# A change to a kernel

A Trainium2 kernel in Tile. Each change is traced through the code before it is run; then its result is given, and at the end why.

## The inputs

From the reference program:

~~~python
kernel_name = 'mk_gnn_preln_d2_gnn_r8_d3d61d'
~~~

The reference program's inputs, by name, type and shape:

~~~text
x: float32 [1250, 1024]
src: int32 [20000]
dst: int32 [20000]
edge_weight: float32 [20000]
L0_gnn_wenc: float32 [500, 1024]
L0_gnn_benc: float32 [500]
L0_gnn_wdec: float32 [1024, 500]
L0_gnn_bdec: float32 [1024]
L0_gnn_conv_weight: float32 [500, 500]
L0_gnn_lin_weight: float32 [500, 500]
L1_gnn_W: float32 [1024, 1024]
L1_gnn_b: float32 [1024]
~~~

## The kernel

This version passes the check below. Parts that the changes do not touch are left out, as marked.

~~~python
from contextlib import ExitStack
import concourse.bass as bass
import concourse.tile as tile
from concourse import mybir
from concourse.masks import make_identity
from concourse._compat import with_exitstack
F32 = mybir.dt.float32
FR = mybir.dt.float32r
F16 = mybir.dt.float16
BF16 = mybir.dt.bfloat16
I32 = mybir.dt.int32
AF = mybir.ActivationFunctionType
OP = mybir.AluOpType
AX = mybir.AxisListType
P = 128
EPS = 1e-5
MAGIC = 1.5 * 2.0**23
N_BIG = 18
N_MID = 14
WARM = 22
@with_exitstack
def kernel_body(
# ... lines 23 to 37 left out
):
    nc = tc.nc
    N, D = x.shape
    E = src.shape[0]
    EMB = conv.shape[0]
    T = 125
    NT = N // T
    KD = D // P
    EC = EMB // T
    CH = 2 * T
    NCH = N // CH
    HALF = D // 2
    GS = 5
    NG = N // GS
    NB = NG // T
    GRAN = 8
    WIN = P
    NW = (E - WIN) // GRAN + 1
    NS = E // GRAN
    PB = 5
    APARTS = ((0, 4), (4, 4), (8, 2))
    ctx.enter_context(tc.manual_schedule())
    const = ctx.enter_context(tc.tile_pool(name="const", bufs=1))
    mem = ctx.enter_context(tc.tile_pool(name="mem", bufs=1))
    small = ctx.enter_context(tc.tile_pool(name="small", bufs=4))
    dram = ctx.enter_context(tc.tile_pool(name="dram", bufs=1, space=bass.MemoryType.DRAM))
    ps_acc = ctx.enter_context(tc.tile_pool(name="ps_acc", bufs=4, space=bass.MemoryType.PSUM))
    ps_t = ctx.enter_context(tc.tile_pool(name="ps_t", bufs=2, space=bass.MemoryType.PSUM))
    ps_oh = ctx.enter_context(tc.tile_pool(name="ps_oh", bufs=2, space=bass.MemoryType.PSUM))
    class Slots:
        def __init__(self, tag, n):
            self.tag = tag
            self.free = list(range(n))
            self.of = {}
        def tile(self, shape, dtype, name):
            i = self.free.pop(0)
            t = mem.tile(shape, dtype, tag=f"{self.tag}{i}", name=name)
            self.of[name] = i
            return t
        def give(self, *names):
            for name in names:
                self.free.append(self.of.pop(name))
    big = Slots("big", N_BIG)
    mid = Slots("mid", N_MID)
    win = dram.tile([NW, 3, WIN], F32, name="win")
    x1_d = dram.tile([NT, P, D], F32, name="x1_d")
    c_d = dram.tile([NT, P, N], BF16, name="c_d")
    dinv_d = dram.tile([N], F32, name="dinv_d")
    def move(dst_, src_):
        n = dst_.shape[0]
        m = n - n % 16
        nc.sync.dma_start(dst_[:m], src_[:m])
        if m < n:
            nc.sync.dma_start(dst_[m:], src_[m:])
# ... lines 92 to 94 left out
    def rows(a, t):
        return a[: min(P, N - t * T)]
    def load_x(t):
        xs[t] = mid.tile([P, D], F32, f"x{t}")
        move(rows(xs[t], t), rows(x[t * T :, :], t))
    load_x(0)
    load_x(1)
    wencf = [mid.tile([P, 2, EMB], F32, f"wencf{j}") for j in range(KD // 2)]
    for j, f in enumerate(wencf):
        nc.sync.dma_start(f, wenc_v[:, 2 * j : 2 * j + 2, :])
    benc_sb = const.tile([T, EC], F32, name="benc_sb")
    nc.sync.dma_start(benc_sb, benc)
    dsb = const.tile([T, NS // T, GRAN], I32, name="dsb")
# ... lines 108 to 115 left out
    half_neg = const.tile([P, NT], F32, name="half_neg")
    nc.vector.memset(half_neg, -0.5)
    table = const.tile([P, 1], F32, name="table")
    nc.scalar.activation(table, half_neg[:, 0:1], AF.Sigmoid)
    idle = const.tile([P, 512], BF16, name="idle")
    nc.vector.memset(idle, 0.0)
    warm = ps_oh.tile([P, 512], F32, tag="poh", name="warm")
    for _ in range(WARM):
        nc.tensor.matmul(warm, idle[:, :P], idle, start=True, stop=True)
    ident = const.tile([P, P], F32, name="ident")
    make_identity(nc, ident)
    ident_b = const.tile([P, P], BF16, name="ident_b")
    nc.vector.tensor_copy(ident_b, ident)
    ones_b = const.tile([P, 1], BF16, name="ones_b")
    nc.vector.memset(ones_b, 1.0)
    ones_f = const.tile([P, 1], F32, name="ones_f")
    nc.vector.memset(ones_f, 1.0)
    ints = mid.tile([P, 512], I32, "ints")
    nc.gpsimd.iota(ints[:, :NG], pattern=[[GS, NG]], base=0, channel_multiplier=0)
    thr = const.tile([P, NG], F16, name="thr")
    nc.vector.tensor_copy(thr, ints[:, :NG])
    nc.gpsimd.iota(ints[:, NG : NG + P], pattern=[[1, P]], base=0, channel_multiplier=0)
    cols = const.tile([P, P], BF16, name="cols")
    nc.vector.tensor_copy(cols, ints[:, NG : NG + P])
    nc.gpsimd.iota(
        ints[:T, NG + P : NG + P + NB], pattern=[[GS * T, NB]], base=0, channel_multiplier=GS
    )
    base_f = const.tile([T, NB], F32, name="base_f")
    nc.vector.tensor_copy(base_f, ints[:T, NG + P : NG + P + NB])
    mid.give("ints")
    def stats(xt, mv):
        st = small.tile([T, 2, 6], F32, name="st")
        for i in range(2):
            nc.vector.bn_stats(st[:, i, :], xt[:T, i * HALF : (i + 1) * HALF])
        nc.vector.bn_aggr(mv, st)
    def root(mv, rs):
        ve = small.tile([T, 1], F32, name="ve")
        nc.vector.tensor_scalar_add(ve, mv[:, 1:2], EPS)
        nc.gpsimd.tensor_tensor(rs[:, 0:1], ve, half_neg[:T, 0:1], op=OP.pow)
    def shift(mv, rs):
        nc.vector.scalar_tensor_tensor(
            rs[:, 1:2], mv[:, 0:1], -1.0, rs[:, 0:1], op0=OP.mult, op1=OP.mult
        )
    def relu(to, xt, rs):
        nc.scalar.activation(to, xt, AF.Relu, bias=rs[:, 1:2], scale=rs[:, 0:1])
    def half_transposed(t, q, pool=ps_t, tag="pt"):
        hi, lo = hn[t // 2]
        at = slice(t % 2 * T, (t % 2 + 1) * T)
        p = pool.tile([P, 512], F32, tag=tag, name="pt")[:, : 4 * T].rearrange("p (k n) -> p k n", k=4)
        for k in range(4):
            kk = 4 * q + k
            nc.tensor.transpose(p[:, k, :], xs[t][:T, kk * P : (kk + 1) * P], ident[:T, :T])
        ks = slice(4 * q, 4 * q + 4)
        nc.scalar.copy(hi[:, ks, at], p)
        nc.vector.tensor_sub(lo[:, ks, at], p, hi[:, ks, at])
    hn = {}
    def begin_chunk(c):
        hn[c] = tuple(big.tile([P, KD, CH], FR, f"hn{s}{c}") for s in "hl")
    norms = {}
    def row_stats(t):
        norms[t] = tuple(small.tile([T, 2], F32, name=n) for n in ("mv", "rs"))
        stats(xs[t], norms[t][0])
        root(*norms[t])
    def normed(t):
        shift(*norms[t])
        relu(xs[t][:T], xs[t][:T], norms[t][1])
    wenc.extend(big.tile([P, 2, 2, EMB], FR, f"wenc{j}") for j in range(KD // 2))
    def high_wenc(j):
        nc.scalar.copy(wenc[j][:, 0], wencf[j])
    def low_wenc(j, low=nc.vector):
        low.tensor_sub(wenc[j][:, 1], wencf[j], wenc[j][:, 0])
        mid.give(f"wencf{j}")
# ... lines 188 to 201 left out
    high_wenc(2)
    low_wenc(2, nc.gpsimd)
    row_stats(2)
    high_wenc(3)
    low_wenc(3)
    def pairs(ap):
        names = "abcdef"[: len(ap.shape) - 1]
        return ap.rearrange(f"{' '.join(names)} (y z) -> {' '.join(names)} y z", z=2)
    PARTS = ((0, 0), (0, 1), (1, 0))
    def product(p, terms):
        for part, (i, j) in enumerate(PARTS):
            for n, (left, right) in enumerate(terms):
                nc.tensor.matmul(
                    p, left[i], right[j],
                    start=(part == 0 and n == 0), stop=(part == 2 and n == len(terms) - 1),
                )
    edges = {}
    def edge_starts():
        smp = const.tile([T, NS // T, 2], F16, name="smp")
# ... lines 221 to 223 left out
        for h in range(2):
            c = big.tile([T, nj, NG], BF16, f"cmp{h}")
# ... lines 226 to 229 left out
            )
            both.append(c)
        c, half = both[0], nj // 2
        nc.vector.tensor_add(c, c, both[1])
        nc.vector.tensor_add(c[:, :half], c[:, :half], c[:, half:])
        edges["below"] = c
    def edge_rows():
        c = edges["below"]
        half = c.shape[1] // 2
        ps = ps_t.tile([P, 512], F32, tag="pt", name="pstart")
        for b in range(NB):
            for j in range(half):
                nc.tensor.matmul(
                    ps[:T, b : b + 1], c[:, j, b * T : (b + 1) * T], ones_b[:T],
                    start=(j == 0), stop=(j == half - 1),
                )
        big.give("cmp0", "cmp1")
        sf = const.tile([T, NB], F32, name="sf")
        row = const.tile([T, NB], I32, name="row")
        nc.vector.tensor_scalar(sf, ps[:T, :NB], -1.0, 0.0, op0=OP.add, op1=OP.max)
        nc.vector.tensor_scalar(row, sf, float(NW - 1), None, op0=OP.min)
        edges["row"] = row
    def edge_gather():
        row = edges["row"]
        ed = big.tile([T, NB, 3, WIN], F32, "ed")
        for b in range(NB):
            nc.gpsimd.indirect_dma_start(
                out=ed[:, b].rearrange("p f e -> p (f e)"), out_offset=None,
                in_=win.rearrange("r f e -> r (f e)"),
                in_offset=bass.IndirectOffsetOnAxis(ap=row[:, b : b + 1], axis=0),
            )
        edges["ed"] = ed
    def edge_fields():
        ed = edges["ed"]
        wk = big.tile([T, 7, NB, WIN], F32, "wk")
        sf, df, dd, m, a, key, r = (wk[:, i] for i in range(7))
        f5 = mid.tile([T, NB, 5, WIN], BF16, "f5")
        nc.vector.tensor_copy(sf, ed[:, :, 0, :].bitcast(I32))
        nc.vector.tensor_copy(df, ed[:, :, 1, :].bitcast(I32))
        nc.vector.tensor_tensor(
            dd, df, base_f.unsqueeze(2).to_broadcast([T, NB, WIN]), op=OP.subtract
        )
        nc.vector.tensor_scalar(m, dd, 0.0, None, op0=OP.is_ge)
        hit = edges["hits"] = const.tile([T, 1], F32, name="hit")
        nc.vector.scalar_tensor_tensor(
            m.rearrange("p b e -> p (b e)"), dd.rearrange("p b e -> p (b e)"), float(GS),
            m.rearrange("p b e -> p (b e)"), op0=OP.is_lt, op1=OP.mult, accum_out=hit,
        )
        nc.vector.tensor_scalar(a, sf, 1.0 / T, -0.496, op0=OP.mult, op1=OP.add)
        nc.vector.tensor_scalar(a, a, MAGIC, None, op0=OP.add)
        nc.vector.tensor_scalar(a, a, -MAGIC, None, op0=OP.add)
        nc.vector.scalar_tensor_tensor(f5[:, :, 0, :], a, -float(T), sf, op0=OP.mult, op1=OP.add)
        nc.vector.scalar_tensor_tensor(key, a, float(GS), dd, op0=OP.mult, op1=OP.add)
        nc.vector.scalar_tensor_tensor(key, key, 1.0, m, op0=OP.add, op1=OP.mult)
        nc.vector.tensor_scalar(f5[:, :, 1, :], key, -1.0, None, op0=OP.add)
        w = ed[:, :, 2, :]
        nc.vector.tensor_copy(f5[:, :, 2, :], w)
        nc.vector.tensor_sub(r, w, f5[:, :, 2, :])
        nc.vector.tensor_copy(f5[:, :, 3, :], r)
        nc.vector.tensor_sub(f5[:, :, 4, :], r, f5[:, :, 3, :])
        edges["f5"] = f5
        big.give("ed", "wk")
    def edge_columns():
        f5 = edges["f5"]
        eb = const.tile([P, NG, 2], BF16, name="eb")
        ed4 = mid.tile([P, NG * 8], BF16, "ed4")
        ek = ed4[:, : NG * 2].rearrange("p (g z) -> p g z", z=2)
        ew = ed4[:, NG * 2 :].rearrange("p (g q z) -> p g q z", q=3, z=2)
        for b in range(NB):
            p = ps_t.tile([P, 5, T + 1], BF16, tag="pt", name=f"pe{b}")
            for f in range(5):
                nc.tensor.transpose(p[:, f, :T], f5[:, b, f, :], ident_b[:T, :T])
            gs = slice(b * T, (b + 1) * T)
            nc.vector.tensor_copy(eb[:, gs], p[:, 0, :T].unsqueeze(2).to_broadcast([P, T, 2]))
            nc.vector.tensor_copy(ek[:, gs], p[:, 1, :T].unsqueeze(2).to_broadcast([P, T, 2]))
            for q in range(3):
                nc.vector.tensor_copy(
                    ew[:, gs, q], p[:, 2 + q, :T].unsqueeze(2).to_broadcast([P, T, 2])
                )
        edges.update(eb=eb, ek=ek, ew=ew)
        mid.give("f5")
    def edge_count():
        hp = ps_t.tile([P, 4, T], F32, tag="pt", name="hp")
        nc.tensor.matmul(hp[:1, 0, 0:1], edges["hits"], ones_f[:T], start=True, stop=True)
        hit_i = const.tile([1, 1], I32, name="hit_i")
        nc.vector.tensor_copy(hit_i, hp[:1, 0, 0:1])
        edges["hit"] = hit_i
    A = {}
    C = {}
    degp = const.tile([T, NT, NT], F32, name="degp")
    M = GS * NT
    STEPS = CH // (PB * GS)
    built = []
    def one_hots(n):
        gs = slice(n * PB, (n + 1) * PB)
        eb, ek, ew = edges["eb"], edges["ek"], edges["ew"]
        t = mid.tile([P, PB * (P + 4 * M)], BF16, f"oh{n}")
        bo = t[:, : PB * P].rearrange("p (g b) -> p g b", g=PB)
# ... lines 328 to 336 left out
        nc.vector.tensor_tensor(
            pairs(mv[:, :, 1:4, :]),
            pairs(mv[:, :, 0, :]).unsqueeze(2).to_broadcast([P, PB, 3, M // 2, 2]),
            ew[:, gs].unsqueeze(3).to_broadcast([P, PB, 3, M // 2, 2]), op=OP.mult,
        )
        built.append((n, bo, mv))
    def adjacency():
        n, bo, mv = built.pop(0)
        c, i = divmod(n, STEPS)
        if i == 0:
            A[c] = [big.tile([T, 2, m, CH], FR, f"A{c}_{q}") for q, (_, m) in enumerate(APARTS)]
        p = ps_oh.tile([P, 512], F32, tag="poh", name="poh")[:, : PB * 2 * M].rearrange(
            "p (g m) -> p g m", g=PB
        )
        for g in range(PB):
            left = bo[:, g, :]
            nc.tensor.matmul(
                p[:, g, :], left, mv[:, g, 0:2, :].rearrange("p q m -> p (q m)"),
                start=True, stop=False,
            )
            nc.tensor.matmul(p[:, g, M:], left, mv[:, g, 2, :], start=False, stop=False)
            nc.tensor.matmul(p[:, g, M:], left, mv[:, g, 3, :], start=False, stop=True)
        mid.give(f"oh{n}")
        v = p.rearrange("p g (w a d) -> p w a g d", w=2, d=GS)
# ... lines 361 to 365 left out
        ]
        for whole, hi, lo in parts:
            nc.scalar.copy(hi, whole)
        per = T // (PB * GS)
        j, k = divmod(n, per)
        if k == 0:
            C[j] = mid.tile([P, NT, T], BF16, f"cnt{j}")
# ... lines 373 to 375 left out
        )
        for whole, hi, lo in parts:
            nc.vector.tensor_sub(lo, whole, hi)
        if k == per - 1:
            nc.vector.tensor_add(C[j][:T, j, :], C[j][:T, j, :], ident_b[:T, :T])
            nc.vector.tensor_reduce(degp[:, :, j], C[j][:T], AX.X, OP.add)
            move(c_d[:, :, j * T : (j + 1) * T].rearrange("a p d -> p a d"), C[j])
            mid.give(f"cnt{j}")
    todo = list(range(NG // PB))
    owed = [0.0]
    def edge_work(n):
        owed[0] += n
        while owed[0] >= 1 - 1e-6 and (todo or built):
            owed[0] -= 1
            if todo:
                one_hots(todo.pop(0))
            if len(built) > 2 or not todo:
                adjacency()
    hT = {}
    def encoded(c, ec, p):
        hf = mid.tile([T, CH], F32, f"hf{c}_{ec}")
        nc.scalar.activation(
            hf, p[:T, :CH], AF.Sigmoid, bias=benc_sb[:, ec : ec + 1], scale=1.0
        )
        nc.scalar.copy(hT[c][:, 0, ec, :], hf)
        nc.vector.tensor_sub(hT[c][:, 1, ec, :], hf, hT[c][:, 0, ec, :])
        mid.give(f"hf{c}_{ec}")
    def encode(c, between):
        hi, lo = hn[c]
        hT[c] = big.tile([T, 2, EC, CH], FR, f"hT{c}")
        def left(k, ec, s):
            return wenc[k // 2][:, s, k % 2, ec * T : (ec + 1) * T]
        if c == 0:
            ps = [ps_acc.tile([P, 512], F32, tag="acc", name="penc") for _ in range(EC)]
            for k in range(KD):
                for ec in range(EC):
                    for n, (i, j) in enumerate(PARTS):
                        nc.tensor.matmul(
                            ps[ec][:T, :CH], left(k, ec, i), (hi, lo)[j][:, k, :],
                            start=(k == 0 and n == 0), stop=(k == KD - 1 and n == 2),
                        )
                between(k)
            for ec in range(EC):
                encoded(c, ec, ps[ec])
        else:
            for ec in range(EC):
                p = ps_acc.tile([P, 512], F32, tag="acc", name="penc")
                product(
                    p[:T, :CH],
                    [([left(k, ec, s) for s in range(2)], (hi[:, k, :], lo[:, k, :])) for k in range(KD)],
                )
                encoded(c, ec, p)
                between(ec)
        big.give(f"hnh{c}", f"hnl{c}")
    staged = {}
    def load(n, view, name, extra=None):
        f = mid.tile([P, 1024], F32, f"{name}f")
        size = 1
        for w in view.shape[1:]:
            size *= w
        fv = f[:n, :size]
        if len(view.shape) == 3:
            fv = fv.rearrange("p (a b) -> p a b", a=view.shape[1])
        move(fv, view)
        if extra is not None:
            nc.sync.dma_start(f[n : n + 1, :size], extra.rearrange("(a b) -> a b", a=1))
            n += 1
        staged[name] = (f[:n, :size], n, size)
    def split(name, low):
        f, n, size = staged.pop(name)
        w = big.tile([n, 2, size], FR, name)
        nc.scalar.copy(w[:, 0], f)
        low.tensor_sub(w[:, 1], f, w[:, 0])
        mid.give(f"{name}f")
        return w
    def load_square(ap, name):
        v = ap.rearrange("(k p) e -> p k e", p=T)
        for j in range(2):
            load(T, v[:, 2 * j : 2 * j + 2, :], f"{name}{j}")
    def split_square(name):
        ws = [split(f"{name}{j}", nc.gpsimd) for j in range(2)]
        return lambda k, s: ws[k // 2][:, s, (k % 2) * EMB : (k % 2 + 1) * EMB]
    hl = {}
    h2 = {}
    def linear(c, lin, between):
        hl[c] = mid.tile([T, EC, CH], F32, f"hl{c}")
        for ec in range(EC):
            es = slice(ec * T, (ec + 1) * T)
            p = ps_acc.tile([P, 512], F32, tag="acc", name="plin")
            product(
                p[:T, :CH],
                [
                    ([lin(k, s)[:, es] for s in range(2)], [hT[c][:, s, k, :] for s in range(2)])
                    for k in range(EC)
                ],
            )
            nc.scalar.copy(hl[c][:, ec, :], p[:T, :CH])
            between()
    def convolve(c, cv, between):
        h2[c] = big.tile([T, 2, 2, EMB], FR, f"h2_{c}")
        for i in range(2):
            p = ps_acc.tile([P, 512], F32, tag="acc", name="pconv")
# ... lines 478 to 486 left out
            nc.vector.tensor_sub(h2[c][:, 1, i, :], p[:T, :EMB], h2[c][:, 0, i, :])
            between()
        big.give(f"hT{c}")
    aggT = {}
    def aggregate(c, between):
        agg = aggT[c] = big.tile([T + 1, 2, EC, CH], FR, f"agg{c}")
        nc.gpsimd.memset(agg[96:, 0, 0, :].bitcast(F32), 1.0)
        nc.gpsimd.memset(agg[96:, 1, 0, :].bitcast(F32), 0.0)
        for ec in range(EC):
            es = slice(ec * T, (ec + 1) * T)
            p = ps_acc.tile([P, 512], F32, tag="acc", name="pagg")
            terms = []
            for (a0, n), t in zip(APARTS, A[c]):
                for a in range(n):
                    s_ = a0 + a
                    terms.append(
                        (
                            [h2[s_ // 2][:, s, s_ % 2, es] for s in range(2)],
                            [t[:, s, a, :] for s in range(2)],
                        )
                    )
            product(p[:T, :CH], terms)
            h = hl[c][:, ec, :]
            nc.vector.tensor_add(h, h, p[:T, :CH])
            nc.scalar.copy(agg[:T, 0, ec], h)
            nc.vector.tensor_sub(agg[:T, 1, ec], h, agg[:T, 0, ec])
            between()
        big.give(*(f"A{c}_{i}" for i in range(len(APARTS))))
        mid.give(f"hl{c}")
    begin_chunk(1)
    cv = lin = None
    for c in range(NCH):
        def between_first(k):
            if k == 0:
                normed(2)
                row_stats(3)
            elif k == 2:
                normed(3)
            elif k == 4:
                half_transposed(2, 0)
                half_transposed(2, 1)
            elif k == 6:
                half_transposed(3, 0)
                half_transposed(3, 1)
                mid.give("x2", "x3")
                row_stats(4)
            elif k == 7:
                normed(4)
                row_stats(5)
        def between(ec):
            t = 2 * c + 2
            if t < NT:
                if ec == 0:
                    begin_chunk(c + 1)
                    half_transposed(t, 0)
                    half_transposed(t, 1)
                    normed(t + 1)
                elif ec == 1:
                    half_transposed(t + 1, 0)
                elif ec == 2:
                    half_transposed(t + 1, 1)
                    mid.give(f"x{t}", f"x{t + 1}")
                    if t + 2 < NT:
                        row_stats(t + 2)
                elif t + 2 < NT:
                    normed(t + 2)
                    row_stats(t + 3)
            if (c, ec) == (1, 0):
                load_x(6)
                load_x(7)
            elif (c, ec) == (1, 1):
                edge_starts()
                load_x(8)
                load_x(9)
            elif (c, ec) == (1, 3):
                edge_rows()
                edge_gather()
            elif (c, ec) == (2, 2):
                edge_fields()
            elif (c, ec) == (3, 0):
                edge_columns()
                load_square(linT, "lin")
            elif (c, ec) == (3, 3):
                edge_count()
            elif (c, ec) == (4, 0):
                load_square(conv, "conv")
            elif (c, ec) == (4, 1):
                parts["lin"] = split_square("lin")
            if (c, ec) > (3, 0):
                edge_work(10 / 7)
        parts = {}
        if c == 0:
            encode(c, between_first)
        else:
            encode(c, between)
    lin = parts["lin"]
    big.give(*(f"wenc{j}" for j in range(KD // 2)))
    for c in range(NCH):
        linear(c, lin, lambda: edge_work(0.5))
        if c == 1:
            cv = split_square("conv")
    big.give("lin0", "lin1")
    for c in range(NCH):
        convolve(c, cv, lambda: edge_work(1))
    big.give("conv0", "conv1")
    wdec_v = wdecT.rearrange("(k p) e -> p k e", p=T)
    wdec = []
    for c in range(NCH):
        aggregate(c, lambda: edge_work(22 / 16))
        if c == 1:
            load(T, wdec_v[:, 0, :], "wdec0", bdec)
            load(T, wdec_v[:, 1, :], "wdec1")
        elif c == 2:
            load(T, wdec_v[:, 2, :], "wdec2")
            load(T, wdec_v[:, 3, :], "wdec3")
            load_x(0)
        elif c == 3:
            wdec.extend(split(f"wdec{k}", nc.gpsimd) for k in range(EC))
            load_x(1)
    big.give(*(f"h2_{c}" for c in range(NCH)))
    mid.give("ed4")
    dinv = const.tile([T, NT], F32, name="dinv")
    deg = const.tile([T, NT], F32, name="deg")
    nc.vector.tensor_reduce(deg, degp, AX.X, OP.add)
    nc.gpsimd.tensor_tensor(dinv, deg, half_neg[:T], op=OP.pow)
    nc.sync.dma_start(dinv_d.rearrange("(t p) -> p t", p=T), dinv)
    CPARTS = ((0, 4), (4, 4), (8, 2))
    ct, cr = {}, {}
    sc = const.tile([T, NT], F32, name="sc")
    def load_counts(c):
        for t in (2 * c, 2 * c + 1):
            cr[t] = mid.tile([P, N], BF16, f"cr{t}")
            move(cr[t], c_d[t])
    def begin_counts(c):
        ct[c] = [mid.tile([T, m, CH], FR, f"ct{c}_{q}") for q, (_, m) in enumerate(CPARTS)]
    def counts(c, n):
        i, q = divmod(n, 3)
        t = 2 * c + i
        k0, m = CPARTS[q]
        p = ps_t.tile([P, 4, 2 * T], BF16, tag="pt", name="pct")
        for k in range(m):
            nc.tensor.transpose(
                p[:T, k, :T], cr[t][:T, (k0 + k) * T : (k0 + k + 1) * T], ident_b[:T, :T]
            )
        nc.scalar.copy(ct[c][q][:, :, i * T : (i + 1) * T], p[:T, :m, :T])
    def bias_factor(t):
        sp = small.tile([T, 2], F32, name="sp")
        for q in range(2):
            junk = mid.tile([T, N // 2], F32, f"junk{t}_{q}")
            nc.vector.scalar_tensor_tensor(
                junk, cr[t][:T, q * (N // 2) : (q + 1) * (N // 2)], 1.0, dinv_b[q],
                op0=OP.mult, op1=OP.mult, accum_out=sp[:, q : q + 1],
            )
            mid.give(f"junk{t}_{q}")
        mid.give(f"cr{t}")
        nc.vector.tensor_add(sc[:, t : t + 1], sp[:, 0:1], sp[:, 1:2])
        nc.vector.tensor_scalar(
            sc[:, t : t + 1], sc[:, t : t + 1], dinv[:, t : t + 1], None, op0=OP.mult
        )
    rs2 = const.tile([T, NT, 2], F32, name="rs2")
    y, yf, w1 = {}, {}, []
    w1_v = w1T.rearrange("(k p) e -> p k e", p=P)
    b1_sb = mid.tile([T, D], F32, "b1")
    dinv_b = [mid.tile([T, N // 2], F32, f"dinv_b{q}") for q in range(2)]
    def low_of_y(t):
        nc.vector.tensor_sub(y[t][:, 1], yf[t], y[t][:, 0])
        mid.give(f"yf{t}")
    for t in range(NT):
# ... lines 655 to 657 left out
        for half in range(2):
            cs = slice(half * HALF, (half + 1) * HALF)
            p = ps_acc.tile([P, 512], F32, tag="acc", name="pdec")
            terms = []
            for k in range(EC):
                r = T + (k == 0)
                terms.append(
                    (
                        [aggT[c][:r, s, k, ns] for s in range(2)],
# ... lines 667 to 673 left out
        mv = small.tile([T, 2], F32, name="mv")
# ... lines 675 to 680 left out
        shift(mv, rs)
        nc.vector.tensor_scalar(rs, rs, dinv[:, t : t + 1], None, op0=OP.mult)
        if t == NT - 1:
            low_of_y(t - 1)
        yf[t] = mid.tile([T, D], F32, f"yf{t}")
        y[t] = big.tile([T, 2, D], FR, f"y{t}")
# ... lines 687 to 689 left out
        if i == 1:
            big.give(f"agg{c}")
        if t == 2:
            nc.sync.dma_start(b1_sb, b1.partition_broadcast(T))
            for q in range(2):
# ... lines 695 to 697 left out
                )
        elif t == 3:
            load_counts(0)
            begin_counts(0)
        elif 5 <= t < 8:
            counts(0, 2 * (t - 5))
            counts(0, 2 * (t - 5) + 1)
        if 4 <= t < 7:
            load(P, w1_v[:, t - 4, :], f"w1_{t - 4}")
        if 6 <= t < 9:
            w1.append(split(f"w1_{t - 6}", nc.gpsimd))
    low_of_y(NT - 1)
    big.give(*(f"wdec{k}" for k in range(EC)))
    for k in range(len(w1), KD):
        load(P, w1_v[:, k, :], f"w1_{k}")
        w1.append(split(f"w1_{k}", nc.vector))
    bias_factor(0)
    bias_factor(1)
    z = {}
    def gathered(c):
        z[c] = [mid.tile([P, 2, 2, CH], FR, f"z{c}_{q}") for q in range(KD // 2)]
        groups = [list(range(6)), [6], [7]] if c == 0 else [[m] for m in range(KD)]
        for ms in groups:
            ps = [
                (ps_oh if i < len(ms) - 4 else ps_acc).tile(
                    [P, 512], F32, tag="poh" if i < len(ms) - 4 else "acc", name="pz"
                )
                for i in range(len(ms))
            ]
            for k in range(NT):
                for m, p in zip(ms, ps):
                    for s in range(2):
                        nc.tensor.matmul(
                            p[:, :CH], y[k][:, s, m * P : (m + 1) * P], ct[c][k // 4][:, k % 4, :],
                            start=(k == 0 and s == 0), stop=(k == NT - 1 and s == 1),
                        )
            for m, p in zip(ms, ps):
                nc.scalar.copy(z[c][m // 2][:, 0, m % 2, :], p[:, :CH])
                nc.vector.tensor_sub(
                    z[c][m // 2][:, 1, m % 2, :], p[:, :CH], z[c][m // 2][:, 0, m % 2, :]
                )
        mid.give(*(f"ct{c}_{q}" for q in range(len(CPARTS))))
    def finish(c):
        x1 = {}
        for t in (2 * c, 2 * c + 1):
            r = mid.tile([P, D], F32, f"res{t}")
            move(rows(r, t), rows(x1_d[t], t))
            x1[t] = r[:T]
            nc.vector.scalar_tensor_tensor(
                x1[t], b1_sb, sc[:, t : t + 1], x1[t], op0=OP.mult, op1=OP.add
            )
        units = [(2 * c + i, half) for i in range(2) for half in range(2)]
        ps = {u: ps_acc.tile([P, 512], F32, tag="acc", name="pout") for u in units}
        def multiply(u, m):
            t, half = u
            for n, (i, j) in enumerate(PARTS):
                nc.tensor.matmul(
                    ps[u][:T, :], z[c][m // 2][:, i, m % 2, (t % 2) * T : (t % 2 + 1) * T],
                    w1[m][:, j, half * HALF : (half + 1) * HALF],
                    start=(m == 0 and n == 0), stop=(m == KD - 1 and n == 2),
                )
        more = c + 1 < NCH
        if more:
            begin_counts(c + 1)
        for m in range(KD // 2):
            for u in units:
                multiply(u, m)
            if more:
                counts(c + 1, m)
        for n, u in enumerate(units):
            t, half = u
            for m in range(KD // 2, KD):
                multiply(u, m)
            if more and n < 2:
                counts(c + 1, 4 + n)
            cs = slice(half * HALF, (half + 1) * HALF)
            nc.vector.scalar_tensor_tensor(
                x1[t][:, cs], ps[u][:T, :], dinv[:, t : t + 1], x1[t][:, cs],
                op0=OP.mult, op1=OP.add,
            )
            move(out[t * T : (t + 1) * T, cs], x1[t][:, cs])
        mid.give(*(f"res{2 * c + i}" for i in range(2)), *(f"z{c}_{q}" for q in range(KD // 2)))
    for c in range(NCH):
        if c + 1 < NCH:
            load_counts(c + 1)
        gathered(c)
        finish(c)
        if c + 1 < NCH:
            bias_factor(2 * c + 2)
            bias_factor(2 * c + 3)
    return nc.values_load(edges["hit"], min_val=0, max_val=E)
TABLES = 2
BLK = 8
EARLIER = 1024.0
@with_exitstack
def tile_any_edges(
# ... lines 794 to 803 left out
    conv: bass.AP,
    linT: bass.AP,
    w1T: bass.AP,
    b1: bass.AP,
    out: bass.AP,
):
    nc = tc.nc
    N, D = x.shape
    E = src.shape[0]
    EMB = conv.shape[0]
    NN = N * N
    NT = -(-N // P)
    KD = D // P
    EC = 4
    EP = EMB // EC
    HALF = D // 2
    NC = -(-E // P)
    node_tiles = [(t * P, min(P, N - t * P)) for t in range(NT)]
    node_chunks = [(t, node_tiles[t : t + 4]) for t in range(0, NT, 4)]
    const = ctx.enter_context(tc.tile_pool(name="const", bufs=1))
    small = ctx.enter_context(tc.tile_pool(name="small", bufs=3))
    dram = ctx.enter_context(tc.tile_pool(name="dram", bufs=1, space=bass.MemoryType.DRAM))
    ps_acc = ctx.enter_context(tc.tile_pool(name="ps_acc", bufs=4, space=bass.MemoryType.PSUM))
    ps_t = ctx.enter_context(tc.tile_pool(name="ps_t", bufs=2, space=bass.MemoryType.PSUM))
    ps_mm = ctx.enter_context(tc.tile_pool(name="ps_mm", bufs=2, space=bass.MemoryType.PSUM))
    tables = [dram.tile([NN + P, 2], F32, name=f"table{r}") for r in range(TABLES)]
    key_d = dram.tile([NC, P], F32, name="key_d")
    ident = const.tile([P, P], F32, name="ident")
    make_identity(nc, ident)
    eps = const.tile([P, 1], F32, name="eps")
    nc.vector.memset(eps, EPS)
    x1 = [const.tile([P, D], F32, name=f"x1_{t}") for t in range(NT)]
    hh = const.tile([P, EC * N + NT * EMB], F32, tag="hh", name="hh")
    hlT = hh[:EP, : EC * N].rearrange("p (c n) -> p c n", c=EC)
    h2 = hh[:, EC * N :].rearrange("p (t e) -> p t e", t=NT)
    wts = const.tile([P, KD * EMB + 2 * EC * EMB], F32, tag="wts", name="wts")
    wenc_sb = wts[:, : KD * EMB].rearrange("p (k e) -> p k e", k=KD)
    conv_sb = wts[:EP, KD * EMB : KD * EMB + EC * EMB].rearrange("p (k e) -> p k e", k=EC)
    lin_sb = wts[:EP, KD * EMB + EC * EMB :].rearrange("p (k e) -> p k e", k=EC)
    wdec_sb = const.tile([EP, EC, D], F32, name="wdec_sb")
    benc_sb = const.tile([EP, EC], F32, name="benc_sb")
    bias_d = const.tile([P, D], F32, tag="bias", name="bias_d")
    def layernorm_stats(t, pt, mv):
        st = small.tile([P, 2, 6], F32, name="st")
        for i in range(2):
            nc.vector.bn_stats(st[:pt, i, :], x1[t][:pt, i * HALF : (i + 1) * HALF])
        nc.vector.bn_aggr(mv, st[:pt])
    def layernorm_scale(n, m, mv, rs):
        nc.scalar.activation(rs[:n, :m, 0], mv[:n, :m, 1], AF.Sqrt, bias=eps[:n], scale=1.0)
        nc.vector.reciprocal(rs[:n, :m, 0], rs[:n, :m, 0])
        nc.vector.scalar_tensor_tensor(
            rs[:n, :m, 1], mv[:n, :m, 0], -1.0, rs[:n, :m, 0], op0=OP.mult, op1=OP.mult
        )
    with tc.tile_pool(name="first", bufs=2) as work, tc.tile_pool(name="edges", bufs=1) as ep:
        zeros = ep.tile([P, N], F32, name="zeros")
        nc.gpsimd.memset(zeros, 0.0)
        ndiff = ep.tile([P, P], I32, name="ndiff")
        nc.gpsimd.iota(ndiff, pattern=[[1, P]], base=0, channel_multiplier=-1)
        spare_i = ep.tile([P, 1], I32, name="spare_i")
        nc.gpsimd.iota(spare_i, pattern=[[0, 1]], base=NN, channel_multiplier=1)
        for r in range(TABLES):
            rows = tables[r][:NN, :].rearrange("(s d) c -> s (d c)", s=N)
            for t, (n0, pt) in enumerate(node_tiles):
                for i in range(2):
                    nc.scalar.dma_start(rows[n0 : n0 + pt, i * N : (i + 1) * N], zeros[:pt, :])
            nc.scalar.dma_start(tables[r][NN:, :], zeros[:, :2])
        full, tail = E // P, E % P
        keycol = ep.tile([P, NC], F32, name="keycol")
        for c0 in range(0, NC, P):
# ... lines 873 to 875 left out
            for what, arr in (("s", src), ("d", dst)):
                e = work.tile([P, P], I32, tag=f"edge_{what}", name=f"edge_{what}{c0}")
# ... lines 878 to 884 left out
                )
                ids.append(e)
            key = work.tile([P, P], F32, name=f"key{c0}", tag="key")
            nc.vector.scalar_tensor_tensor(
                key[:n], ids[0][:n], float(N), ids[1][:n], op0=OP.mult, op1=OP.add
            )
            nc.sync.dma_start(key_d[c0 : c0 + n, :], key[:n])
            pk = ps_t.tile([P, 4, P], F32, tag="pt", name=f"pk{c0}")
            nc.tensor.transpose(pk[:, 0, :n], key[:n, :], ident[:n, :n])
            nc.vector.tensor_copy(keycol[:, c0 : c0 + n], pk[:, 0, :n])
        count_w = ep.tile([P, P], F32, name="count_w")
        nc.vector.tensor_scalar(count_w, ndiff, 0.0, EARLIER, op0=OP.is_lt, op1=OP.mult)
        nc.vector.tensor_scalar_add(count_w, count_w, 1.0)
        spare = ep.tile([P, 1], F32, name="spare")
        nc.vector.tensor_copy(spare, spare_i)
        to_spare = ep.tile([P, NC], F32, name="to_spare")
        nc.vector.tensor_scalar(to_spare, keycol, -1.0, spare, op0=OP.mult, op1=OP.add)
        rows_of = {}
        def load_edges(b):
            c0 = b * BLK
            n = min(E, (c0 + BLK) * P) - c0 * P
            kb = work.tile([P, BLK * P], F32, tag="kb", name=f"kb{b}")
            wb = work.tile([P, BLK * P], F32, tag="wb", name=f"wb{b}")
            nc.sync.dma_start(
                kb[:, :n], key_d.rearrange("c p -> (c p)")[c0 * P : c0 * P + n].partition_broadcast(P)
            )
            nc.sync.dma_start(wb[:, :n], edge_weight[c0 * P : c0 * P + n].partition_broadcast(P))
            rows_of[b] = kb, wb
        def scatter(b):
            c0 = b * BLK
            kb, wb = rows_of.pop(b)
            val = ep.tile([P, BLK, 2], F32, tag="val", bufs=4, name=f"val{b}")
            spared = ep.tile([P, BLK], F32, tag="spared", bufs=2, name=f"spared{b}")
            idx = ep.tile([P, BLK], I32, tag="idx", bufs=4, name=f"idx{b}")
            chunks = [(c, min(P, E - c * P)) for c in range(c0, min(c0 + BLK, NC))]
            for c, w in chunks:
                j = c - c0
                for i, by in enumerate((wb[:w, j * P : j * P + w], count_w[:w, :w])):
                    same = ep.tile([P, P], F32, tag="same", bufs=2, name=f"same{c}_{i}")
                    nc.vector.scalar_tensor_tensor(
                        same[:w, :w], kb[:w, j * P : j * P + w], keycol[:w, c : c + 1], by,
                        op0=OP.is_equal, op1=OP.mult, accum_out=val[:w, j, i : i + 1],
                    )
            for w in sorted({w for _, w in chunks}, reverse=True):
# ... lines 929 to 954 left out
        done = [0]
        def edges(n):
            for b in range(done[0], min(done[0] + n, nb)):
                scatter(b)
                if b + 2 < nb:
                    load_edges(b + 2)
            done[0] += n
        edges(2)
        mv = ep.tile([P, NT, 2], F32, name="mv1")
        nc.vector.memset(mv, 0.0)
        rs = ep.tile([P, NT, 2], F32, name="rs1")
# ... lines 966 to 970 left out
        hT = ep.tile([EP, EC, N], F32, name="hT")
        for c0, tiles in [(t, node_tiles[t : t + 2]) for t in range(0, NT, 2)]:
            nodes = sum(pt for _, pt in tiles)
            m0 = tiles[0][0]
            hnT = work.tile([P, KD, 2 * P], F32, tag="hnT", name=f"hnT{c0}")
            for i, (n0, pt) in enumerate(tiles):
                t = c0 + i
                hn = work.tile([P, D], F32, tag="hn", name=f"hn{t}")
# ... lines 979 to 982 left out
                for g in range(2):
                    p = ps_t.tile([P, 4, P], F32, tag="pt", name=f"pt{t}_{g}")
# ... lines 985 to 992 left out
            for ec in range(EC):
                p = ps_acc.tile([P, 512], F32, tag="acc", name=f"ph{c0}_{ec}")
# ... lines 995 to 1003 left out
            for i, (n0, pt) in enumerate(tiles):
                p = ps_mm.tile([P, 512], F32, tag="mm", name=f"ph2_{c0 + i}")
# ... lines 1006 to 1011 left out
            for ec in range(EC):
                p = ps_acc.tile([P, 512], F32, tag="acc", name=f"pl{c0}_{ec}")
# ... lines 1014 to 1021 left out
    w1_sb = const.tile([P, KD, D], F32, tag="wts", name="w1_sb")
    nc.sync.dma_start(w1_sb, w1T.rearrange("(k p) e -> p k e", p=P))
    bias_1 = const.tile([P, D], F32, tag="bias", name="bias_1")
    nc.sync.dma_start(bias_1, b1.partition_broadcast(P))
    second = ctx.enter_context(tc.tile_pool(name="second", bufs=1))
    cT = second.tile([P, NT, N], F32, name="cT")
    degp = second.tile([P, NT, len(node_chunks)], F32, name="degp")
    nc.vector.memset(degp, 0.0)
    mv2 = second.tile([P, NT, 2], F32, name="mv2")
    nc.vector.memset(mv2, 0.0)
    rs2 = second.tile([P, NT, 2], F32, name="rs2")
    for n, (t0, tiles) in enumerate(node_chunks):
        m0 = tiles[0][0]
        nodes = sum(pt for _, pt in tiles)
        acc = [ps_acc.tile([P, 512], F32, tag="acc", name=f"pa{n}_{ec}") for ec in range(EC)]
        for s, (s0, sp) in enumerate(node_tiles):
            parts = []
            for r in range(TABLES):
                raw = second.tile([P, 512, 2], F32, tag="raw", bufs=4, name=f"raw{n}_{s}_{r}")
# ... lines 1041 to 1052 left out
            p = ps_t.tile([P, 4, P], F32, tag="pt", name=f"pc{n}_{s}")
# ... lines 1054 to 1062 left out
        aggT = second.tile([EP, EC, 512], F32, tag="aggT", name=f"aggT{n}")
        for ec in range(EC):
# ... lines 1065 to 1067 left out
        for i, (n0, pt) in enumerate(tiles):
            t = t0 + i
            for half in range(2):
                p = ps_mm.tile([P, 512], F32, tag="mm", name=f"pd{t}_{half}")
# ... lines 1072 to 1082 left out
    dinv = second.tile([P, NT], F32, name="dinv")
# ... lines 1084 to 1088 left out
    g = const.tile([P, NT, D], F32, tag="hh", name="g")
    for t, (n0, pt) in enumerate(node_tiles):
        hn = second.tile([P, D], F32, tag="raw", bufs=4, name=f"hn2_{t}")
# ... lines 1092 to 1094 left out
        hnT = second.tile([P, KD, P], F32, tag="raw", bufs=4, name=f"hn2T_{t}")
        for q in range(2):
            p = ps_t.tile([P, 4, P], F32, tag="pt", name=f"pt2_{t}_{q}")
# ... lines 1098 to 1103 left out
        for half in range(2):
            cols = slice(half * HALF, (half + 1) * HALF)
            p = ps_mm.tile([P, 512], F32, tag="mm", name=f"pg{t}_{half}")
# ... lines 1107 to 1113 left out
    for t, (n0, pt) in enumerate(node_tiles):
        o = second.tile([P, D], F32, tag="raw", bufs=4, name=f"o{t}")
        for half in range(2):
            cols = slice(half * HALF, (half + 1) * HALF)
            p = ps_acc.tile([P, 512], F32, tag="acc", name=f"po{t}_{half}")
# ... lines 1119 to 1128 left out
def kernel(x, src, dst, edge_weight, L0_gnn_wenc, L0_gnn_benc, L0_gnn_wdec, L0_gnn_bdec,
# ... lines 1130 to 1142 left out
    for name, a in ins.items():
        a = _np.ascontiguousarray(a)
        arrays[f"in_{name}_dram"] = a
        args.append(nc.dram_tensor(f"in_{name}_dram", a.shape, mybir.dt.from_np(a.dtype), kind="ExternalInput").ap())
    args.append(nc.dram_tensor("out_0_dram", tuple(x.shape), F32, kind="ExternalOutput").ap())
# ... lines 1148 to 1154 left out
~~~

## The check

Each version is built for the chip and then run in the instruction-level simulator with its race detector on. The run must end, and the outputs must be finite and agree with the reference within bounds. A version can fail by a data race, a semaphore race, a deadlock, NaN or inf, wrong values, a read of memory that it has not written, or a refusal by the build. The simulator fills memory that was never written with NaN and refuses most reads of bytes that still belong to an earlier tile. Tile gives a tile its slot at its first write; tiles of one tag take their slots in the order in which the code first writes them, while other ready work may be reordered; a deadlock over slots is found when the kernel is built. The race detector takes semaphore waits and drains, with what follows from them, as order. Queue order serves between TensorE's matmuls and transposes, except in the row-tile case below; on another engine it does not order a compute instruction's write after an earlier compute instruction's read, whatever the distance. It also counts as data races, when nothing orders them, two engines on one PSUM bank and 32-partition quadrant, reads included; two matmuls from different row tiles of one tiling mode into one bank and quadrant; and two Pool instructions in which different Q7 cores both read or both write the same 16 partitions, the cores being counted from each operand's start partition. A wait on an engine's compute instruction covers its earlier compute instructions. Most reads of SBUF or PSUM bytes last written under another tensor's name are refused, padding included.

## Change 1, to the kernel above

~~~diff
--- before.py
+++ after.py
@@ -261,33 +261,36 @@
         edges["ed"] = ed
     def edge_fields():
         ed = edges["ed"]
-        wk = big.tile([T, 7, NB, WIN], F32, "wk")
+        wk = edges["wk"] = big.tile([T, 7, NB, WIN], F32, "wk")
         sf, df, dd, m, a, key, r = (wk[:, i] for i in range(7))
-        f5 = mid.tile([T, NB, 5, WIN], BF16, "f5")
-        nc.vector.tensor_copy(sf, ed[:, :, 0, :].bitcast(I32))
-        nc.vector.tensor_copy(df, ed[:, :, 1, :].bitcast(I32))
-        nc.vector.tensor_tensor(
+        f5 = edges["f5"] = mid.tile([T, NB, 5, WIN], BF16, "f5")
+        hit = edges["hits"] = const.tile([T, 1], F32, name="hit")
+        w = ed[:, :, 2, :]
+        pool, vec = nc.gpsimd, nc.vector
+        pool.tensor_copy(sf, ed[:, :, 0, :].bitcast(I32))
+        pool.tensor_scalar(a, sf, 1.0 / T, -0.496, op0=OP.mult, op1=OP.add)
+        pool.tensor_scalar(a, a, MAGIC, None, op0=OP.add)
+        pool.tensor_scalar(a, a, -MAGIC, None, op0=OP.add)
+        vec.tensor_copy(df, ed[:, :, 1, :].bitcast(I32))
+        vec.tensor_tensor(
             dd, df, base_f.unsqueeze(2).to_broadcast([T, NB, WIN]), op=OP.subtract
         )
-        nc.vector.tensor_scalar(m, dd, 0.0, None, op0=OP.is_ge)
-        hit = edges["hits"] = const.tile([T, 1], F32, name="hit")
-        nc.vector.scalar_tensor_tensor(
+        vec.tensor_scalar(m, dd, 0.0, None, op0=OP.is_ge)
+        vec.scalar_tensor_tensor(
             m.rearrange("p b e -> p (b e)"), dd.rearrange("p b e -> p (b e)"), float(GS),
             m.rearrange("p b e -> p (b e)"), op0=OP.is_lt, op1=OP.mult, accum_out=hit,
         )
-        nc.vector.tensor_scalar(a, sf, 1.0 / T, -0.496, op0=OP.mult, op1=OP.add)
-        nc.vector.tensor_scalar(a, a, MAGIC, None, op0=OP.add)
-        nc.vector.tensor_scalar(a, a, -MAGIC, None, op0=OP.add)
+        vec.tensor_copy(f5[:, :, 2, :], w)
+        pool.tensor_sub(r, w, f5[:, :, 2, :])
+        pool.tensor_copy(f5[:, :, 3, :], r)
+        pool.tensor_sub(f5[:, :, 4, :], r, f5[:, :, 3, :])
+    def edge_keys():
+        wk, f5 = edges["wk"], edges["f5"]
+        sf, df, dd, m, a, key, r = (wk[:, i] for i in range(7))
         nc.vector.scalar_tensor_tensor(f5[:, :, 0, :], a, -float(T), sf, op0=OP.mult, op1=OP.add)
         nc.vector.scalar_tensor_tensor(key, a, float(GS), dd, op0=OP.mult, op1=OP.add)
         nc.vector.scalar_tensor_tensor(key, key, 1.0, m, op0=OP.add, op1=OP.mult)
         nc.vector.tensor_scalar(f5[:, :, 1, :], key, -1.0, None, op0=OP.add)
-        w = ed[:, :, 2, :]
-        nc.vector.tensor_copy(f5[:, :, 2, :], w)
-        nc.vector.tensor_sub(r, w, f5[:, :, 2, :])
-        nc.vector.tensor_copy(f5[:, :, 3, :], r)
-        nc.vector.tensor_sub(f5[:, :, 4, :], r, f5[:, :, 3, :])
-        edges["f5"] = f5
         big.give("ed", "wk")
     def edge_columns():
         f5 = edges["f5"]
@@ -407,16 +410,21 @@
             return wenc[k // 2][:, s, k % 2, ec * T : (ec + 1) * T]
         if c == 0:
             ps = [ps_acc.tile([P, 512], F32, tag="acc", name="penc") for _ in range(EC)]
-            for k in range(KD):
+            def multiply(ec, k):
+                for n, (i, j) in enumerate(PARTS):
+                    nc.tensor.matmul(
+                        ps[ec][:T, :CH], left(k, ec, i), hn[c][j][:, k, :],
+                        start=(k == 0 and n == 0), stop=(k == KD - 1 and n == 2),
+                    )
+            for k in range(KD // 2):
                 for ec in range(EC):
-                    for n, (i, j) in enumerate(PARTS):
-                        nc.tensor.matmul(
-                            ps[ec][:T, :CH], left(k, ec, i), (hi, lo)[j][:, k, :],
-                            start=(k == 0 and n == 0), stop=(k == KD - 1 and n == 2),
-                        )
+                    multiply(ec, k)
                 between(k)
             for ec in range(EC):
+                for k in range(KD // 2, KD):
+                    multiply(ec, k)
                 encoded(c, ec, ps[ec])
+                between(KD // 2 + ec)
         else:
             for ec in range(EC):
                 p = ps_acc.tile([P, 512], F32, tag="acc", name="penc")
@@ -516,21 +524,20 @@
     begin_chunk(1)
     cv = lin = None
     for c in range(NCH):
-        def between_first(k):
-            if k == 0:
+        def between_first(n):
+            if n == 0:
                 normed(2)
                 row_stats(3)
-            elif k == 2:
+            elif n == 3:
                 normed(3)
-            elif k == 4:
+            elif n == 5:
                 half_transposed(2, 0)
                 half_transposed(2, 1)
-            elif k == 6:
+            elif n == 7:
                 half_transposed(3, 0)
                 half_transposed(3, 1)
                 mid.give("x2", "x3")
                 row_stats(4)
-            elif k == 7:
                 normed(4)
                 row_stats(5)
         def between(ec):
@@ -561,19 +568,21 @@
             elif (c, ec) == (1, 3):
                 edge_rows()
                 edge_gather()
-            elif (c, ec) == (2, 2):
+            elif (c, ec) == (2, 3):
                 edge_fields()
             elif (c, ec) == (3, 0):
+                edge_keys()
+                load_square(linT, "lin")
+            elif (c, ec) == (3, 1):
                 edge_columns()
-                load_square(linT, "lin")
             elif (c, ec) == (3, 3):
                 edge_count()
             elif (c, ec) == (4, 0):
                 load_square(conv, "conv")
             elif (c, ec) == (4, 1):
                 parts["lin"] = split_square("lin")
-            if (c, ec) > (3, 0):
-                edge_work(10 / 7)
+            if (c, ec) > (3, 1):
+                edge_work(1)
         parts = {}
         if c == 0:
             encode(c, between_first)
@@ -582,7 +591,7 @@
     lin = parts["lin"]
     big.give(*(f"wenc{j}" for j in range(KD // 2)))
     for c in range(NCH):
-        linear(c, lin, lambda: edge_work(0.5))
+        linear(c, lin, lambda: edge_work(0.65))
         if c == 1:
             cv = split_square("conv")
     big.give("lin0", "lin1")
@@ -710,9 +719,7 @@
     big.give(*(f"wdec{k}" for k in range(EC)))
     for k in range(len(w1), KD):
         load(P, w1_v[:, k, :], f"w1_{k}")
-        w1.append(split(f"w1_{k}", nc.vector))
-    bias_factor(0)
-    bias_factor(1)
+        w1.append(split(f"w1_{k}", nc.vector if k < 5 else nc.gpsimd))
     z = {}
     def gathered(c):
         z[c] = [mid.tile([P, 2, 2, CH], FR, f"z{c}_{q}") for q in range(KD // 2)]
@@ -781,6 +788,9 @@
         if c + 1 < NCH:
             load_counts(c + 1)
         gathered(c)
+        if c == 0:
+            bias_factor(0)
+            bias_factor(1)
         finish(c)
         if c + 1 < NCH:
             bias_factor(2 * c + 2)
~~~

### Trace

1. The hunks, in order.
 - `edge_fields`: `wk` and `f5` go into `edges`. The `sf`/`a` chain and the `r` residues move to `pool`. The last four key operations become `edge_keys`, which also gives back `ed` and `wk`.
 - `encode`, c == 0: k 0..3 across all ec, then k 4..7 per ec; four `acc` banks.
 - `between_first`: work at n = 0, 3, 5, 7.
 - `between`: `edge_fields` at (2,3), `edge_keys` at (3,0), `edge_columns` at (3,1); `edge_work(1)` under `> (3, 1)`.
 - `linear`: `edge_work(0.65)` instead of 0.5.
 - w1 splits with k ≥ 5 go to gpsimd.
 - `bias_factor(0)` and `(1)` move behind `gathered(0)`; mid slots `cr0` and `cr1` live longer.

2. Are the Pool operands in `edge_fields` legal? `ed`, `wk` and `f5` are SBUF tiles, and every operand starts at partition 0 with T = 125 rows. Each Q7 core therefore reads what it wrote itself in `sf`, `a`, `r` and f5 plane 3. The one crossing from VectorE, `vec.tensor_copy(f5[:, :, 2, :], w)` before `pool.tensor_sub(r, w, f5[:, :, 2, :])`, is a tile dependency that Tile waits on. No PSUM operand reaches the Pool engine.

3. Does `edge_keys` find its inputs written? It reads `a`, `sf` (Pool) and `dd`, `m` (VectorE), all issued at (2,3); it runs at (3,0). Planes 0 and 1 of f5 are written there, and `edge_columns` transposes all five planes at (3,1). The give of `ed` and `wk` now follows their last readers. `hits` is read at (3,3). Closed.

4. Encode of chunk 0. For bank ec the first matmul is k = 0, n = 0 with start, the last is k = 7, n = 2 with stop. Each ec has its own `[P, 512]` F32 bank, so interleaving clears nothing of another group. `encoded` reads bank ec after its k = 7. Callback indices are 0..3 from the first loop and `KD // 2 + ec` = 4..7 from the second, so 0, 3, 5 and 7 are all reached. `normed(2)` (0) precedes `half_transposed(2, ·)` (5); `row_stats(3)` (0) and `normed(3)` (3) precede `half_transposed(3, ·)` (7). At 7 `row_stats(4)`, `normed(4)`, `row_stats(5)` follow in that order. Closed.

5. Mid slots at the moved `bias_factor`. Inside `gathered(0)` the live names are b1 (1), dinv_b (2), ct0 (3), cr0..cr3 (4) and z0 (4): 14 of `N_MID = 14`. Then ct0 goes back (11 live), each junk takes one, and cr0 and cr1 go back (9). `finish(0)` adds res 2 and ct1 3: 14 again. `free.pop(0)` never meets an empty list. `sc[:, 0:2]` is written before `finish(0)` reads it.

6. Constants for the edge schedule. `APARTS` sums to 10 = NT, so N = 1250, NG = 250, and `todo` holds NG // PB = 50 entries. CH = 250 gives STEPS = 10, so A[c] is made by adjacency n = 10c .. 10c + 9. EC is 4, NCH is 5.

7. How many units does each adjacency need? In `edge_work` a unit does one `one_hots`, and `if len(built) > 2 or not todo:` an adjacency. Unit 1: built 1, none. Unit 2: built 2, none. Unit 3: built 3, adjacency n = 0. A middle unit 25 does n = 22. Unit 50 empties `todo` and does n = 47. Unit 51 does n = 48, unit 52 does n = 49. Hence A[c] for c < 4 is whole after 10(c+1) + 2 units, and A[4] after 52.

8. The budget before the change. Callbacks above (3,0) are (3,1), (3,2), (3,3), (4,0)..(4,3): 7 × 10/7 = 10. Linear: 20 × 0.5 = 10. Convolve: 5 × 2 × 1 = 10. Four aggregates before the last: 16 × 22/16 = 22. The sum is 52, exactly what A[4] needs, which also shows that no other call is hidden.

9. The budget after the change. Callbacks above (3,1): (3,2), (3,3), (4,0)..(4,3), 6 × 1 = 6. Linear: 20 × 0.65 = 13. Convolve: 10. Sum 29, one unit short of the former 30. At the start of aggregate c the total is 29 + 5.5c: 29, 34.5, 40, 45.5, 51, against needs of 12, 22, 32, 42, 52. The first four hold; the last does not.

10. Could rounding give the missing unit? `owed[0] >= 1 - 1e-6` forgives a millionth, and 51 is a whole unit below 52. Could `aggregate(4)` do it itself in time? Its `between()` comes after `product(p[:T, :CH], terms)` of ec = 0, so unit 52 is issued after that product.

11. What that product reads. Terms for c = 4 take `[t[:, s, a, :] for s in range(2)]`, all 250 columns of each A4 tile. Adjacency n = 49 (c = 4, i = 9) has not been issued, so its 25-column share of the high and low planes is unwritten. The exact slices are in lines left out, but ten steps fill 250 columns and each step's PSUM tile holds PB × GS = 25 destinations. The program order makes this a read ahead of any write, so Tile has no producer to wait for. A4 stands in recycled `big` slots, so these bytes belong to an earlier tile or were never written.

12. Does something fail sooner in the build? Big slots: during `aggregate(0)` h2 5 + agg 1 + A0..A3 12 = 18 of 18, as at adjacency 30; in `aggregate(2)` h2 5 + agg 3 + A2..A4 9 = 17. In the last convolve before its give: h2 and hT 6 + conv 2 + A 9 = 17. Encoding 4: hn 2, hT 5, wenc 4, lin 2, A0 3 = 16. No refusal arises there. The gpsimd splits of w1 use the same SBUF operands as the earlier ones for wdec.

13. Weighing. The Pool moves, the regrouped encode and the later bias factors close. The re-timed edge budget leaves 51 units where 52 are needed, on every schedule, so the first product of `aggregate(4)` should read the last 25 columns of A4 before adjacency 49 writes them. The forecast is a refused read of unwritten or foreign bytes; NaN downstream would be only its consequence.

Verdict before the run: it reads memory that it has not written, or goes out of bounds (chance of passing: 4 in 100).

### Result

The version read memory that it had not written, or went out of bounds.

~~~text
RuntimeError: Attempt to read data for sbuf tensor A4_0_3095 (id: 211) accessed memory that's potentially conflicting with
  - A0_2_1044 (line 74, id: 131)
~~~

## Trying a fix

Steps 9 to 11 found it. A4_0_3095 (id 211) is the A4 tile read by `aggregate(4)`; A0_2_1044 (id 131) is the earlier tile under its unwritten columns. The repair must supply unit 52 beforehand; `linear`, which set the short rate, restores the old total of 30.

~~~diff
--- before.py
+++ after.py
@@ -592,5 +592,5 @@
     big.give(*(f"wenc{j}" for j in range(KD // 2)))
     for c in range(NCH):
-        linear(c, lin, lambda: edge_work(0.65))
+        linear(c, lin, lambda: edge_work(0.7))
         if c == 1:
             cv = split_square("conv")
~~~

The budget becomes 6 + 20 × 0.7 + 10 + 22 = 52, so adjacency 49 precedes `aggregate(4)`; rounding in 0.7 lies far inside the 1e-6 allowance. From convolve on, the big slot use is the old one, and linear peaks near 15 of 18 big and 12 of 14 mid slots. The remaining risk is a fault hidden in the late `bias_factor` calls or the Pool splits of w1, which looks small. Chance of passing: 90 in 100.

The patched version passed the check.

The run confirms the budget of 52, though not on a chip. The patch cures the fault: adjacency 49 is now issued before `aggregate(4)` starts. It gives up only the rate 0.65; the rates in `between` or the aggregate loop could supply the unit too. `linear` alone did not set the shortage: `between` fell from 10 units to 6, and the rise from 0.5 to 0.65 made up three of those four. "12 of 14 mid slots" is wrong: the printed lines peak at 10, since the staged `conv` tiles are returned before `hl4` is taken.

## Why change 1 failed

The rule that decides is write before read in program order: the tenth `adjacency` of a chunk must be issued before the first `product` of its `aggregate`, because Tile has no earlier writer of those columns to wait for. It comes from the code; the refusal of foreign bytes comes from the check. Before the change the calls summed to exactly 52, with no unit to spare. The reader is likely a matmul of that product. A chip would multiply the stale bytes into the sums (not run).

The trace in hindsight. The forecast was right. Step 9 decided it, with the need from step 7; step 10 closed the rounding and the late callback. Recounted, the needs 12, 22, 32, 42, 52 and the starts 29, 34.5, 40, 45.5, 51 hold. The mid count of 14 and the big counts of 18, 17, 17 and 16 hold too.

Step 8's claim that the equality "shows that no other call is hidden" was an inference about left-out lines, and step 11's slices were inferred from PB × GS = 25. The results fit both. The failing run settles step 11's open alternative: the bytes belonged to an earlier tile. The patched version passed, so no second fault lay behind the first under this check.

To carry over. When a change re-times a metered work queue, total the units issued before each consumer and compare them with the units its last producer needs, counting the queue's lag and whether the consumer reads before its own callback.
